# A change to a kernel

A Trainium2 kernel in raw Bass. Each change is traced through the code before it is run; then its result is given, and at the end why.

## The inputs

The reference program's inputs, by name, type and shape:

~~~text
x: float32 [3125, 128]
src: int32 [100000]
dst: int32 [100000]
edge_attr_64: float32 [100000, 64]
L0_gnn_W1a: float32 [128, 256]
L0_gnn_b1a: float32 [256]
L0_gnn_W2a: float32 [256, 256]
L0_gnn_b2a: float32 [256]
L0_gnn_W1b: float32 [256, 256]
L0_gnn_b1b: float32 [256]
L0_gnn_W2b: float32 [256, 128]
L0_gnn_b2b: float32 [128]
L1_gnn_W1: float32 [128, 256]
L1_gnn_att_l1: float32 [4, 64]
L1_gnn_att_r1: float32 [4, 64]
L1_gnn_b1: float32 [256]
L1_gnn_W2: float32 [256, 128]
L1_gnn_att_l2: float32 [4, 32]
L1_gnn_att_r2: float32 [4, 32]
L1_gnn_b2: float32 [128]
L2_gnn_gcn_w: float32 [4, 128, 128]
L2_gnn_gcn_b: float32 [4, 128]
L2_gnn_gru_w_ih: float32 [4, 384, 128]
L2_gnn_gru_w_hh: float32 [4, 384, 128]
L2_gnn_gru_b_ih: float32 [4, 384]
L2_gnn_gru_b_hh: float32 [4, 384]
L3_gnn_W1: float32 [64, 128]
L3_gnn_b1: float32 [128]
L3_gnn_W2: float32 [128, 128]
L3_gnn_b2: float32 [128]
L3_gnn_W3: float32 [128, 128]
L3_gnn_b3: float32 [128]
L3_gnn_W4: float32 [128, 128]
L3_gnn_b4: float32 [128]
~~~

## The kernel

This version passes the check below. Parts that the changes do not touch are left out, as marked.

~~~python
from contextlib import ExitStack
import concourse.bass as bass
from concourse import mybir
P = 128
N_NODES = 3125
NT = -(-N_NODES // P)
NP = NT * P
E = 100000
STEP = 2 * P
NC = -(-E // STEP) * 2
EP = NC * P
PAD_DST = 4095
# ... lines 13 to 23 left out
I32 = mybir.dt.int32
# ... lines 25 to 28 left out
ds = bass.ds
BIG = 1.0e30
ROUND = 8388608.0
def rows(ap, t, n=1):
    return ap[ds(t * P, n * P), :].rearrange("(n p) w -> p n w", p=P)
class Mem:
# ... lines 35 to 40 left out
    def sb(self, name, shape, dt=F32):
        return self.ctx.enter_context(self.nc.sbuf_tensor(name + self.tag, shape, dt))
    def ps(self, name, shape, dt=F32):
        return self.ctx.enter_context(self.nc.psum_tensor(name + self.tag, shape, dt))
    def sem(self, name):
        self.sems.append(self.nc.alloc_semaphore(name + self.tag))
        return self.sems[-1]
# ... lines 48 to 52 left out
def make_constants(nc, K, D):
    with ExitStack() as ctx:
        m = Mem(nc, ctx)
        dst = m.sb("a_dst", [P, NC], I32)
# ... lines 57 to 61 left out
        rowi = m.sb("a_rowi", [1, NT + 1], I32)
        tiles = m.sb("a_tiles", [1, NT + 1])
        pcount = m.ps("a_pcount", [P, NT + 1])
        loaded, ready, counted, summed = (m.sem(f"a_{n}") for n in ("loaded", "ready", "counted", "summed"))
        with nc.Block() as block:
            @block.sync
            def _(sp):
                sp.dma_start(dst[:, :], D["dst_pc"]).then_inc(loaded, 16)
# ... lines 70 to 78 left out
            def _(dve):
# ... lines 80 to 82 left out
                dve.tensor_copy(dstf[:, :], dst[:, :])
                dve.drain()
                for t in range(1, NT + 1):
                    dve.tensor_scalar(junk[:, :], dstf[:, :], float(t * P), 0.0, ALU.is_lt, ALU.add,
# ... lines 87 to 100 left out
                dve.tensor_tensor(row[:, :], row[:, :], tiles[:, :], ALU.add)
# ... lines 102 to 108 left out
def build_counts(nc, K, D):
    BK = -(-NP // BANK)
    with ExitStack() as ctx:
        m = Mem(nc, ctx)
        dst = m.sb("b_dst", [P, NC], I32)
        src = m.sb("b_src", [P, NC], I32)
        dstf = m.sb("b_dstf", [P, NC + 4 * NT])
        srcf = m.sb("b_srcf", [P, NC + 4 * NT])
# ... lines 117 to 123 left out
        loaded, ready, picked, used, closed, moved, diag, stored = (
            m.sem(f"b_{n}") for n in ("loaded", "ready", "picked", "used", "closed", "moved", "diag", "stored"))
        width = [min(BANK, NP - j * BANK) for j in range(BK)]
        def bounds(eng, t):
            lo = eng.value_load(K["bounds"][0:1, ds(t, 1)], min_val=0, max_val=NC // 2 + NT)
            hi = eng.value_load(K["bounds"][0:1, ds(t + 1, 1)], min_val=1, max_val=NC // 2 + NT)
            return lo, hi
        with nc.Block() as block:
            @block.sync
            def _(sp):
                sp.dma_start(dst[:, :], D["dst_pc"]).then_inc(loaded, 16)
                sp.dma_start(src[:, :], D["src_pc"]).then_inc(loaded, 16)
                with sp.Fori(0, NT) as t:
                    sp.wait_ge(diag, t + 1)
                    sp.dma_start(D["counts"][ds(t * P, P), :], arow[:, :]).then_inc(stored, 16)
# ... lines 139 to 144 left out
            def _(dve):
# ... lines 146 to 150 left out
                dve.tensor_copy(dstf[:, 2 * NT:2 * NT + NC], dst[:, :])
                dve.tensor_copy(srcf[:, 2 * NT:2 * NT + NC], src[:, :])
                dve.drain().then_inc(ready, 1)
                with dve.Fori(0, NT) as t:
                    lo, hi = bounds(dve, t)
                    with dve.Fori(lo, hi) as n:
                        for b in range(2):
                            c = dve.snap((n - t + NT) * 2 + b)
                            dve.wait_ge(used, n * 2 + b + 1)
                            dve.tensor_scalar(pick_dst[:, b, :], lane[:, ds(t * P, P)],
                                              dstf[:, ds(c, 1)], None, ALU.is_equal)
                            dve.tensor_scalar(pick_src[:, b, :], lane[:, :],
                                              srcf[:, ds(c, 1)], None, ALU.is_equal).then_inc(picked, 1)
                    dve.wait_ge(moved, (t + 1) * BK + 1)
                    block_ = arow[:, ds(t * P, P)]
                    dve.tensor_tensor(block_, block_, K["identb"][:, :], ALU.add).then_inc(diag, 1)
            @block.scalar
            def _(act):
                act.sem_inc(moved, 1)
                act.sem_inc(stored, 16)
                with act.Fori(0, NT) as t:
# ... lines 172 to 177 left out
            def _(pe):
                pe.wait_ge(ready, 2)
                with pe.Fori(0, NT) as t:
# ... lines 181 to 185 left out
                    with pe.Fori(lo, hi) as n:
# ... lines 187 to 197 left out
def load_counts(nc, K, D, AT, outdeg=None):
    RB = 5
    with ExitStack() as ctx:
# ... lines 201 to 206 left out
        loaded = [m.sem(f"c_loaded{u}") for u in range(GT)]
        ready, turned_in, act_out, dve_out, free = (m.sem(f"c_{n}") for n in ("ready", "turned", "act_out", "dve_out", "free"))
        with nc.Block() as block:
            @block.sync
            def _(sp):
                with sp.Fori(0, NG) as g:
                    for u in range(GT):
                        sp.wait_ge(free, g * GT + u + 1)
                        sp.dma_start(arows[:, u, :], D["counts"][ds((g * GT + u) * P, P), :]).then_inc(loaded[u], 16)
            @block.tensor
            def _(pe):
# ... lines 218 to 220 left out
                with pe.Fori(0, NG) as g:
# ... lines 222 to 241 left out
            def move(eng, copy, first, out, per):
                with eng.Fori(0, NG) as g:
                    for u in range(GT):
                        for r in range(first, 5, 2):
                            eng.wait_ge(turned_in, (g * GT + u) * 5 + r + 1)
                            copy(AT[:, r * RB:(r + 1) * RB, ds((g * GT + u) * P, P)], turned[r][:, :, :]).then_inc(out, 1)
# ... lines 248 to 252 left out
            def _(dve):
# ... lines 254 to 259 left out
                if outdeg is not None:
                    dve.wait_ge(ready, 2)
                    dve.tensor_scalar(outdeg[:, :], pdeg[:, :], -1.0, None, ALU.add)
                    dve.drain()
def split_rows(nc, source, width, parts, scale=None):
    with ExitStack() as ctx:
# ... lines 266 to 268 left out
        loaded = [m.sem(f"s_loaded{b}") for b in range(NB)]
        hi, rest, mid, rest2, lo = (m.sem(f"s_{n}") for n in ("hi", "rest", "mid", "rest2", "lo"))
        with nc.Block() as block:
            @block.sync
            def _(sp):
                for g in range(NG):
                    if g >= NB:
                        sp.wait_ge(lo, g - NB + 1)
                    sp.dma_start(stage[:, g % NB, :, :], rows(source, g * GT, GT)).then_inc(loaded[g % NB], 16)
# ... lines 278 to 291 left out
            def _(dve):
                for g in range(NG):
                    part = [parts[:, k, g * GT:(g + 1) * GT, :] for k in range(SPLIT)]
                    s = stage[:, g % NB, :, :]
                    if scale is not None:
                        dve.wait_ge(loaded[g % NB], 16 * (g // NB + 1))
                        dve.tensor_tensor(s, s, scale[:, g * GT:(g + 1) * GT].unsqueeze(2).broadcast_to([P, GT, width]),
                                          ALU.mult).then_inc(rest, 1)
# ... lines 300 to 305 left out
def sum_neighbours(pe, AT, parts, banks, f, g, half):
    for j in range(NT):
        for k in range(SPLIT):
            mm = pe.matmul(banks, parts[:, k, j, f * P:(f + 1) * P], AT[:, j, ds(g * GW + half * HW, HW)],
                           start=(j == 0 and k == 0), stop=(j == NT - 1 and k == SPLIT - 1))
    return mm
def norm_stats(dve, y, stats, mv, n):
# ... lines 313 to 318 left out
    dve.tensor_scalar(mv[:, 0:n, 1], mv[:, 0:n, 1], 1e-5, None, ALU.add)
    return dve.drain()
def norm_apply(dve, y, mv, n):
    dve.reciprocal(mv[:, 0:n, 1], mv[:, 0:n, 1])
    dve.drain()
    for u in range(n):
        dve.tensor_scalar(y[:, u, :], y[:, u, :], mv[:, u, 0:1], mv[:, u, 1:2], ALU.subtract, ALU.mult)
    return dve.drain()
def gin_conv(nc, K, D, AT, tag, source, fb, w1, b1, w2, b2, ow, target, residual):
    with ExitStack() as ctx:
        m = Mem(nc, ctx)
        parts = m.sb(f"{tag}_parts", [P, SPLIT, NT, fb * P], BF16)
        split_rows(nc, source, fb * P, parts)
# ... lines 332 to 341 left out
        weights, resid, summed, sums_out, hidden, hidden_out, made, taken, var, dev, done, stored = (
            m.sem(f"{tag}_{n}") for n in ("weights", "resid", "summed", "sums_out", "hidden", "hidden_out", "made",
                                          "taken", "var", "dev", "done", "stored"))
        NS = 2 * fb
        with nc.Block() as block:
            @block.sync
            def _(sp):
# ... lines 349 to 353 left out
                with sp.Fori(0, NG) as g:
# ... lines 355 to 358 left out
                    sp.dma_start(rows(target, g * GT, GT), y[:, :, :]).then_inc(stored, 16)
                sp.wait_ge(stored, 16 * NG + 16)
            @block.tensor
            def _(pe):
                pe.wait_ge(weights, 64)
                with pe.Fori(0, NG) as g:
# ... lines 365 to 384 left out
            def _(act):
                act.wait_ge(weights, 64)
                with act.Fori(0, NG) as g:
# ... lines 388 to 396 left out
            def _(dve):
                dve.sem_inc(taken, 1)
                dve.wait_ge(weights, 64)
                with dve.Fori(0, NG) as g:
                    if residual is not None:
                        dve.wait_ge(resid, g * 16 + 16)
                        dve.tensor_tensor(y[:, :, :], y[:, :, :], b2s[:, :].unsqueeze(1).broadcast_to([P, GT, ow]), ALU.add)
# ... lines 404 to 410 left out
                    for u in range(GT):
                        dve.wait_ge(made, g * GT + u + 1)
                        dve.tensor_tensor(y[:, u, :], pa[u % 4][:, 0:ow], b2s[:, :] if residual is None else y[:, u, :],
                                          ALU.add).then_inc(taken, 1)
# ... lines 415 to 421 left out
HEADS = 4
# ... lines 423 to 429 left out
def attention(nc, K, D, source, fin, w, att_l, att_r, bias, ch, target, elu):
# ... lines 431 to 434 left out
    with ExitStack() as ctx:
# ... lines 436 to 441 left out
        with ExitStack() as ctx2:
# ... lines 443 to 453 left out
            weights, loaded, turned, xt_out, free, xwt_made, xwt_out, xw_made, xw_out, al_made, al_out, ones_in, ar_made = (
                m2.sem(f"t_{n}") for n in ("weights", "loaded", "turned", "xt_out", "free", "xwt_made", "xwt_out",
                                           "xw_made", "xw_out", "al_made", "al_out", "ones_in", "ar_made"))
            NTURN = FB * 2
            with nc.Block() as block:
                @block.sync
                def _(sp):
# ... lines 461 to 464 left out
                    with sp.Fori(0, NG) as g:
                        sp.wait_ge(turned, g * GT * FB + 1)
                        sp.dma_start(x[:, :, :], rows(source, g * GT, GT)).then_inc(loaded, 16)
                @block.tensor
                def _(pe):
# ... lines 470 to 472 left out
                    with pe.Fori(0, NG) as g:
# ... lines 474 to 510 left out
                def _(act):
                    act.sem_inc(xwt_out, 2)
                    with act.Fori(0, NG) as g:
                        for hb in range(HB):
                            for half in range(2):
                                i = hb * 2 + half
                                act.wait_ge(xwt_made, g * 2 * HB + i + 1)
                                act.activation(xwt[:, hb, ds(g * GW + half * HW, HW)], pxt[i % 2][:, 0:HW],
# ... lines 519 to 524 left out
                def _(dve):
# ... lines 526 to 531 left out
                    with dve.Fori(0, NG) as g:
# ... lines 533 to 539 left out
                        for u in range(GT):
                            dve.wait_ge(xw_made, g * GT + u + 2)
                            dve.tensor_copy(xw[:, ds(g * GT + u, 1), :, 0:ch],
# ... lines 543 to 558 left out
        (loaded, query_in, scored, sigmoid, maxed, exps, weighted, turned, turned_out, applied, taken,
         low, low_exp, done, stored, act_passed, pool_passed, sp_passed) = (
            m.sem(f"t_{n}") for n in ("loaded", "query_in", "scored", "sigmoid", "maxed", "exps",
                                      "weighted", "turned", "turned_out", "applied", "taken", "low", "low_exp", "done",
                                      "stored", "act_passed", "pool_passed", "sp_passed"))
        def stages(eng, rounds, early, score, apply, weigh, finish, settle):
            def panels(t, last):
                for h in range(HEADS):
                    ahead = None if last and h + 3 >= HEADS else (t + (h + 3) // HEADS, (h + 3) % HEADS)
                    rounds((t, h), ahead, None if last else (t + 1, h))
# ... lines 569 to 572 left out
                    if ahead:
                        score(*ahead)
# ... lines 575 to 585 left out
            with eng.Fori(0, NT - 1) as t:
# ... lines 587 to 599 left out
        with nc.Block() as block:
            @block.sync
            def _(sp):
                sp.sem_inc(loaded, 16)
                def load(t):
# ... lines 605 to 609 left out
                    sp.dma_start(counts[:, ds(slot, 1), :],
                                 D["counts"][ds(row, P), :].rearrange("p (o s) -> p o s", o=1)).then_inc(loaded, 16)
                def store(t):
                    sp.wait_ge(done, t + 2)
                    sp.dma_start(target[ds(t * P, P), :], out[:, :]).then_inc(stored, 16)
                load(0)
                with sp.Fori(0, NT - 1) as t:
# ... lines 617 to 621 left out
            def _(pool):
                def weigh(t, h):
# ... lines 624 to 626 left out
                    pool.tensor_tensor(panel[h][:, :], panel[h][:, :],
                                       counts[:, ds(t % 2, 1), :].rearrange("p o s -> p (o s)"), ALU.mult).then_inc(weighted, 1)
# ... lines 629 to 668 left out
            def _(act):
                act.sem_inc(sigmoid, 2)
                act.sem_inc(turned_out, 2)
                def take_query(t, h):
                    hb = h // per
                    act.activation(query[:, h % 2, :].unsqueeze(1), xwt[:, hb:hb + 1, ds(t * P, P)],
# ... lines 675 to 708 left out
            def _(dve):
# ... lines 710 to 716 left out
                def score(t, h):
                    n = t * HEADS + h
                    if h == 0:
                        dve.wait_ge(loaded, t * 16 + 32)
                        dve.tensor_scalar(absent[:, :], counts[:, ds(t % 2, 1), :].rearrange("p o s -> p (o s)"),
                                          0.0, -BIG, ALU.is_equal, ALU.mult)
                    dve.wait_ge(sigmoid, n * ROUNDS + ROUNDS + 2)
                    dve.scalar_tensor_tensor(out=panel[h][:, :], in0=al[:, h, :],
                                             scalar=ar[:, ds(t, 1), h:h + 1].rearrange("p o h -> p (o h)"),
                                             in1=panel[h][:, :], op0=ALU.add, op1=ALU.mult)
                    dve.drain()
                    dve.tensor_tensor_reduce(panel[h][:, :], panel[h][:, :], absent[:, :], 1.0, -FAR, ALU.add, ALU.max,
                                             top[:, h, 0:1])
                    dve.drain()
                    dve.scalar_tensor_tensor(out=panel[h][:, :], in0=panel[h][:, :], scalar=0.2, in1=panel[h][:, :],
                                             op0=ALU.mult, op1=ALU.max)
                    dve.scalar_tensor_tensor(out=top[:, h, 1:2], in0=top[:, h, 0:1], scalar=0.2, in1=top[:, h, 0:1],
                                             op0=ALU.mult, op1=ALU.max)
                    dve.drain()
                    dve.tensor_scalar(top[:, h, 1:2], top[:, h, 1:2], -1.0, None, ALU.mult).then_inc(maxed, 1)
                def apply(t, h):
# ... lines 738 to 741 left out
                    dve.tensor_scalar(inv[:, h:h + 1], po[h % 2][:, ch:ch + 1], 1e-16, None, ALU.add)
# ... lines 743 to 745 left out
                    dve.scalar_tensor_tensor(out=out[:, h * ch:(h + 1) * ch], in0=po[h % 2][:, 0:ch],
                                             scalar=inv[:, h:h + 1], in1=biasb[:, h * ch:(h + 1) * ch],
                                             op0=ALU.mult, op1=ALU.add).then_inc(taken, 1)
# ... lines 749 to 755 left out
                def settle(t):
                    if elu:
                        dve.wait_ge(low_exp, t + 1)
                        dve.scalar_tensor_tensor(out=out[:, :], in0=neg[:, :], scalar=-1.0, in1=out[:, :],
                                                 op0=ALU.add, op1=ALU.add)
# ... lines 761 to 763 left out
def softmax_norm(nc, K, source, residual, target):
    with ExitStack() as ctx:
# ... lines 766 to 773 left out
        loaded, step, act_step, stored = (m.sem(f"u_{n}") for n in ("loaded", "step", "act_step", "stored"))
        wide = [P, NT, P]
        with nc.Block() as block:
            @block.sync
            def _(sp):
                sp.dma_start(v[:, :, :], source.rearrange("(t p) f -> p t f", p=P)).then_inc(loaded, 16)
                sp.dma_start(x[:, :, :], residual.rearrange("(t p) f -> p t f", p=P)).then_inc(loaded, 16)
                sp.wait_ge(step, 4)
                sp.dma_start(target.rearrange("(t p) f -> p t f", p=P), x[:, :, :]).then_inc(stored, 16)
                sp.wait_ge(stored, 16)
            @block.scalar
            def _(act):
                act.wait_ge(step, 1)
                act.activation(e[:, :, :], v[:, :, :], ACT.Exp).then_inc(act_step, 1)
                act.wait_ge(step, 2)
                act.activation(total[:, :], total[:, :], ACT.Ln).then_inc(act_step, 1)
                act.wait_ge(step, 3)
                act.activation(mv[:, :, 1], mv[:, :, 1], ACT.Sqrt).then_inc(act_step, 1)
            @block.vector
            def _(dve):
# ... lines 794 to 797 left out
                dve.drain().then_inc(step, 1)
                dve.tensor_tensor(x[:, :, :], x[:, :, :], v[:, :, :], ALU.add)
                dve.wait_ge(act_step, 1)
                dve.tensor_reduce(total[:, :], e[:, :, :], AX_X, ALU.add)
                dve.drain().then_inc(step, 1)
# ... lines 803 to 805 left out
                norm_stats(dve, x, stats, mv, NT).then_inc(step, 1)
                dve.wait_ge(act_step, 3)
                norm_apply(dve, x, mv, NT).then_inc(step, 1)
GATES = 3
def gru_degrees(nc, K, AT, outdeg, from_scale, to_scale):
    Q = NP // SC
    with ExitStack() as ctx:
# ... lines 813 to 815 left out
        ready, made, moved, clipped, rooted = (m.sem(f"d_{n}") for n in ("ready", "made", "moved", "clipped", "rooted"))
# ... lines 817 to 848 left out
def gru_block(nc, K, D, AT, b, source, from_scale, to_scale, parts, target, residual):
    split_rows(nc, source, P, parts, from_scale)
    with ExitStack() as ctx:
# ... lines 852 to 868 left out
        (weights, biases, sums, sums_out, convs, convs_out, gates, gates_out, mixed, tanned, state, turned, taken,
         resid, var, dev, done, stored) = (
            m.sem(f"r_{n}") for n in ("weights", "biases", "sums", "sums_out", "convs", "convs_out", "gates",
# ... lines 872 to 874 left out
        with nc.Block() as block:
            @block.sync
            def _(sp):
# ... lines 878 to 883 left out
                with sp.Fori(0, NG) as g:
# ... lines 885 to 888 left out
                    sp.dma_start(rows(target, g * GT, GT), y[:, :, :]).then_inc(stored, 16)
                sp.wait_ge(stored, 16 * NG + 16)
            @block.tensor
            def _(pe):
                pe.sem_inc(turned, 1)
                pe.wait_ge(weights, 80)
                with pe.Fori(0, NG) as g:
# ... lines 896 to 911 left out
            def _(act):
                act.wait_ge(biases, 1)
                with act.Fori(0, NG) as g:
                    for i in range(2):
                        act.wait_ge(convs, g * 2 + i + 1)
                        act.activation(conv[:, halves[i]], pg[2][i][:, 0:HW], ACT.Identity, bias=bg[:, 0:1]).then_inc(convs_out, 1)
                    for i in range(2):
                        act.wait_ge(gates, g * 6 + i + 1)
                        act.activation(reset[:, halves[i]], pg[0][i][:, 0:HW], ACT.Sigmoid, bias=brz[:, 0:1]).then_inc(gates_out, 1)
                    for i in range(2):
                        act.wait_ge(gates, g * 6 + 3 + i)
                        act.activation(keep[:, halves[i]], pg[1][i][:, 0:HW], ACT.Sigmoid, bias=brz[:, 1:2], scale=-1.0).then_inc(gates_out, 1)
                    act.wait_ge(mixed, g * 2 + 2)
                    act.activation(cand[:, :], cand[:, :], ACT.Tanh, bias=bi[:, 2:3]).then_inc(tanned, 1)
                    if residual is not None:
                        act.wait_ge(var, g + 1)
                        act.activation(mv[:, :, 1], mv[:, :, 1], ACT.Sqrt).then_inc(dev, 1)
            @block.vector
            def _(dve):
                dve.sem_inc(taken, 1)
                dve.wait_ge(weights, 80)
                dve.tensor_tensor(brz[:, :], bi[:, 0:2], bh[:, 0:2], ALU.add)
                dve.drain()
                dve.tensor_scalar(brz[:, 1:2], brz[:, 1:2], -1.0, None, ALU.mult)
                dve.drain().then_inc(biases, 1)
                with dve.Fori(0, NG) as g:
                    for i in range(2):
                        dve.wait_ge(sums, g * 2 + i + 1)
                        dve.tensor_tensor(summed[:, halves[i]], pa[i][:, 0:HW], to_scale[:, ds(g * GW + i * HW, HW)],
                                          ALU.mult).then_inc(sums_out, 1)
                    dve.drain()
                    dve.wait_ge(turned, g * GT + 1)
                    for i in range(2):
                        dve.wait_ge(gates_out, g * 4 + i + 1)
                        dve.wait_ge(gates, g * 6 + 5 + i)
                        dve.scalar_tensor_tensor(out=cand[:, halves[i]], in0=reset[:, halves[i]], scalar=bh[:, 2:3],
                                                 in1=pg[2][i][:, 0:HW], op0=ALU.mult, op1=ALU.add).then_inc(mixed, 1)
                    dve.wait_ge(gates_out, g * 4 + 4)
                    dve.wait_ge(tanned, g + 1)
                    dve.scalar_tensor_tensor(out=cand[:, :], in0=cand[:, :], scalar=0.0, in1=keep[:, :],
                                             op0=ALU.max, op1=ALU.mult).then_inc(state, 1)
                    if residual is None:
                        dve.wait_ge(stored, g * 16 + 16)
                    else:
                        dve.wait_ge(resid, g * 16 + 16)
                    for u in range(GT):
                        if u in (0, 4):
                            dve.wait_ge(turned, g * GT + min(u + 4, GT) + 1)
                        result = pa[u // 4][:, u % 4 * P:(u % 4 + 1) * P]
                        if residual is None:
                            dve.tensor_copy(y[:, u, :], result).then_inc(taken, 1)
                        else:
                            dve.tensor_tensor(y[:, u, :], result, y[:, u, :], ALU.add).then_inc(taken, 1)
                    if residual is not None:
                        dve.drain()
                        norm_stats(dve, y, stats, mv, GT).then_inc(var, 1)
                        dve.wait_ge(dev, g + 1)
                        norm_apply(dve, y, mv, GT)
                    dve.drain()
                    dve.sem_inc(done, 1)
RBF = 64
SUB = 4
STEPS = -(-NC // SUB)
NCS = STEPS * SUB
def edge_messages(nc, K, D, source):
    with ExitStack() as ctx:
        m = Mem(nc, ctx)
        W = SUB * P
        src = m.sb("e_src", [P, NCS], I32)
        dst = m.sb("e_dst", [P, NCS], I32)
        dump = m.sb("e_dump", [P, 1])
        before = m.sb("e_before", [P, P])
        zeros = m.sb("e_zeros", [P, NT + 1, P])
        w1 = m.sb("e_w1", [RBF, P])
        w2 = m.sb("e_w2", [P, P])
        b1 = m.sb("e_b1", [P, 1])
        b2 = m.sb("e_b2", [P, P])
        rbf = m.sb("e_rbf", [P, SUB, RBF])
        rbft = m.sb("e_rbft", [RBF, W])
        hid = m.sb("e_hid", [P, W])
        gate = m.sb("e_gate", [P, W])
        src_row = m.sb("e_src_row", [P, 2, W], I32)
# ... lines 994 to 1004 stand in the diff
        tables, ready, zeroed, passed, sp_passed, pe_passed = (
            m.sem(f"e_{n}") for n in ("tables", "ready", "zeroed", "passed", "sp_passed", "pe_passed"))
        (edges, turned, turned_out, hids, gated, hid_out, filt, filt_out, nears, sames, targets, msgs, merges,
# ... lines 1008 to 1015 stand in the diff
                sp.sem_inc(edges, 16)
                sp.dma_start(src[:, :], D["src_pc2"]).then_inc(tables, 16)
                sp.dma_start(dst[:, :], D["dst_pc2"]).then_inc(tables, 16)
                sp.dma_start(w1[:, :], D["e_W1"]).then_inc(tables, 16)
                sp.dma_start(w2[:, :], D["e_W2"]).then_inc(tables, 16)
                sp.dma_start(b1[:, :], D["e_b1"]).then_inc(tables, 16)
                sp.dma_start(b2[:, :], D["e_b2"].partition_broadcast(P)).then_inc(tables, 16)
                with sp.Fori(0, STEPS) as i:
                    slot, row = sp.snap(i % 2), sp.snap(i * W)
                    sp.wait_ge(edges, i * 32 + 16)
                    sp.sem_inc(sp_passed, 1)
                    sp.wait_ge(turned, i + 1)
                    sp.wait_ge(sames, i + 1)
                    sp.sem_inc(sp_passed, 1)
                    sp.dma_start(rbf[:, :, :],
                                 D["edge_attr"][ds(row, W), :].rearrange("(u p) r -> p u r", p=P)).then_inc(edges, 16)
                    sp.dma_start(src_row[:, ds(slot, 1), :].rearrange("p o e -> p (o e)"),
                                 D["src_row"][0:1, ds(row, W)].broadcast_to([P, W])).then_inc(edges, 16)
            @block.gpsimd
            def _(pool):
                pool.iota(dump[:, :], pattern=[[0, 1]], base=NP, channel_multiplier=1,
                          allow_small_or_imprecise_dtypes=True).then_inc(ready, 1)
                pool.memset(before[:, :], 1.0).then_inc(ready, 1)
                pool.wait_ge(ready, 2)
                pool.affine_select(out=before[:, :], in_=before[:, :], compare_op=ALU.is_gt, fill=0.0, base=0,
                                   pattern=[[-1, P]], channel_multiplier=1).then_inc(ready, 1)
# ... lines 1042 to 1067 stand in the diff
            def _(pe):
                pe.sem_inc(turned, 1)
                pe.sem_inc(hids, 1)
                pe.sem_inc(filt, 1)
                pe.sem_inc(merges, 1)
                pe.wait_ge(tables, 96)
                with pe.Fori(0, STEPS) as i:
                    pe.wait_ge(edges, i * 32 + 48)
                    pe.wait_ge(turned_out, i + 1)
                    pe.sem_inc(pe_passed, 1)
                    for u in range(SUB):
                        mm = pe.transpose(pt[0:RBF, u * P:(u + 1) * P],
                                          rbf[:, u, :], K["identf"][:, :])
                    mm.then_inc(turned, 1)
                    pe.wait_ge(turned_out, i + 2)
                    pe.wait_ge(hid_out, i + 1)
                    pe.matmul(ph[:, :], w1[:, :], rbft[:, :], start=True, stop=True).then_inc(hids, 1)
                    pe.wait_ge(hid_out, i + 2)
                    pe.wait_ge(filt_out, i + 1)
                    for u in range(SUB):
                        mm = pe.matmul(pw[:, u * P:(u + 1) * P], hid[:, u * P:(u + 1) * P], w2[:, :], start=True, stop=True)
                    mm.then_inc(filt, 1)
# ... lines 1090 to 1096 stand in the diff
            def _(act):
                act.sem_inc(turned_out, 1)
                act.sem_inc(hid_out, 1)
                act.sem_inc(merges_out, 1)
                act.wait_ge(tables, 96)
                with act.Fori(0, STEPS) as i:
                    act.wait_ge(hids, i + 1)
                    act.wait_ge(turned, i + 2)
                    act.activation(rbft[:, :], pt[0:RBF, :], ACT.Copy).then_inc(turned_out, 1)
                    act.wait_ge(filt, i + 1)
                    act.wait_ge(hids, i + 2)
                    act.activation(hid[:, :], ph[:, :], ACT.Silu, bias=b1[:, 0:1]).then_inc(hid_out, 1)
                    for u in range(SUB):
                        act.wait_ge(merges, (i + 1) * SUB + 1)
                        act.wait_ge(scattered[u], i * 16 + 16)
                        act.activation(merged[:, u, :], pm[:, u * P:(u + 1) * P], ACT.Copy).then_inc(merges_out, 1)
            @block.vector
            def _(dve):
# ... lines 1115 to 1129 stand in the diff
                    dve.wait_ge(edges, i * 32 + 48)
                    dve.wait_ge(merges, i * SUB + 1)
                    for u in range(SUB):
                        dve.tensor_scalar(same[:, u * P:(u + 1) * P],
                                          src_row[:, ds(i % 2, 1), u * P:(u + 1) * P].rearrange("p o e -> p (o e)"),
                                          srcf[:, u:u + 1], None, ALU.is_equal)
                    dve.drain().then_inc(sames, 1)
                    for u in range(SUB):
                        dve.tensor_tensor_reduce(junk[:, :], same[:, u * P:(u + 1) * P], before[:, :], 1.0, 0.0,
                                                 ALU.mult, ALU.add, earlier[:, u:u + 1])
                        dve.drain()
# ... lines 1141 to 1163 stand in the diff
        w3 = m.sb("n_w3", [P, P])
        w4 = m.sb("n_w4", [P, P])
        b3 = m.sb("n_b3", [P, 1])
        b4 = m.sb("n_b4", [P, P])
        part = m.sb("n_part", [P, SUB, GT, P])
        x = m.sb("n_x", [P, GT, P])
        aggt = m.sb("n_aggt", [P, GW])
        hid = m.sb("n_hid", [P, GW])
        stats = m.sb("n_stats", [P, GT, 6])
        mv = m.sb("n_mv", [P, GT, 2])
        pt = [m.ps(f"n_pt{i}", [P, BANK]) for i in range(2)]
        ph = [m.ps(f"n_ph{i}", [P, BANK]) for i in range(2)]
        po = [m.ps(f"n_po{i}", [P, BANK]) for i in range(2)]
        weights, loaded, x_loaded, added, turned, turned_out, hids, hid_out, outs, var, dev, done, stored, sp_passed = (
            m.sem(f"n_{n}") for n in ("weights", "loaded", "x_loaded", "added", "turned", "turned_out", "hids", "hid_out", "outs",
                                      "var", "dev", "done", "stored", "sp_passed"))
        with nc.Block() as block:
            @block.sync
            def _(sp):
                sp.sem_inc(stored, 16)
                sp.dma_start(w3[:, :], D["e_W3"]).then_inc(weights, 16)
                sp.dma_start(w4[:, :], D["e_W4"]).then_inc(weights, 16)
                sp.dma_start(b3[:, :], D["e_b3"]).then_inc(weights, 16)
                sp.dma_start(b4[:, :], D["e_b4"].partition_broadcast(P)).then_inc(weights, 16)
                with sp.Fori(0, NG) as g:
                    sp.wait_ge(stored, g * 16 + 16)
                    for u in range(SUB):
                        sp.dma_start(part[:, u, :, :], rows(D["acc"][u], g * GT, GT)).then_inc(loaded, 16)
                    sp.dma_start(x[:, :, :], rows(source, g * GT, GT)).then_inc(x_loaded, 16)
                    sp.wait_ge(x_loaded, g * 16 + 16)
                    sp.sem_inc(sp_passed, 1)
                    sp.wait_ge(done, g + 1)
                    sp.dma_start(rows(target, g * GT, GT), x[:, :, :]).then_inc(stored, 16)
                sp.wait_ge(stored, 16 * NG + 16)
            @block.tensor
            def _(pe):
                pe.wait_ge(weights, 64)
                with pe.Fori(0, NG) as g:
                    pe.wait_ge(added, g + 1)
                    for u in range(GT):
                        mm = pe.transpose(pt[u // 4][:, u % 4 * P:(u % 4 + 1) * P], part[:, 0, u, :], K["identf"][:, :])
                    mm.then_inc(turned, 1)
                    pe.wait_ge(turned_out, g + 1)
                    for i in range(2):
                        pe.matmul(ph[i][:, 0:HW], w3[:, :], aggt[:, i * HW:(i + 1) * HW], start=True, stop=True).then_inc(hids, 1)
                    pe.wait_ge(hid_out, g * 2 + 2)
                    for u in range(GT):
                        mm = pe.matmul(po[u // 4][:, u % 4 * P:(u % 4 + 1) * P], hid[:, u * P:(u + 1) * P], w4[:, :],
                                       start=True, stop=True)
                    mm.then_inc(outs, 1)
            @block.scalar
            def _(act):
                act.wait_ge(weights, 64)
                with act.Fori(0, NG) as g:
                    for i in range(2):
                        act.wait_ge(hids, g * 2 + i + 1)
                        act.activation(hid[:, i * HW:(i + 1) * HW], ph[i][:, 0:HW], ACT.Silu, bias=b3[:, 0:1]).then_inc(hid_out, 1)
                    act.wait_ge(var, g + 1)
                    act.activation(mv[:, :, 1], mv[:, :, 1], ACT.Sqrt).then_inc(dev, 1)
            @block.vector
            def _(dve):
                dve.wait_ge(weights, 64)
                with dve.Fori(0, NG) as g:
                    dve.wait_ge(loaded, (g + 1) * SUB * 16)
                    for u in range(1, SUB):
                        dve.tensor_tensor(part[:, 0, :, :], part[:, 0, :, :], part[:, u, :, :], ALU.add)
                        dve.drain()
                    dve.sem_inc(added, 1)
                    dve.wait_ge(x_loaded, g * 16 + 16)
                    dve.tensor_scalar(x[:, :, :], x[:, :, :], 2.0, None, ALU.mult)
                    dve.drain()
                    dve.tensor_tensor(x[:, :, :], x[:, :, :], b4[:, :].unsqueeze(1).broadcast_to([P, GT, P]), ALU.add)
                    dve.wait_ge(turned, g + 1)
                    dve.tensor_copy(aggt[:, 0:4 * P], pt[0][:, :])
                    dve.tensor_copy(aggt[:, 4 * P:GW], pt[1][:, 0:P])
                    dve.drain().then_inc(turned_out, 1)
                    dve.wait_ge(outs, g + 1)
                    for u in range(GT):
                        dve.tensor_tensor(x[:, u, :], x[:, u, :], po[u // 4][:, u % 4 * P:(u % 4 + 1) * P], ALU.add)
                    dve.drain()
# ... lines 1244 to 1247 left out
def gnn_program(nc, D):
# ... lines 1249 to 1260 left out
    with ExitStack() as ctx:
        m = Mem(nc, ctx)
        K = dict(identf=m.sb("identf", [P, P]), identb=m.sb("identb", [P, P], BF16),
                 bounds=m.sb("bounds", [1, NT + 1], I32), first_edge=m.sb("first_edge", [1, NT + 1]))
# ... lines 1265 to 1293 left out
def laid_out(inputs):
# ... lines 1295 to 1315 left out
    src, dst = edges(a["src"], NP - 1, NCS), edges(a["dst"], PAD_DST, NCS)
    out = {
        "x": padded(a["x"], NP),
        "dst_pc": by_chunk(dst[:EP]), "src_pc": by_chunk(src[:EP]),
        "dst_pc2": by_chunk(dst), "src_pc2": by_chunk(src), "src_row": src.reshape(1, -1),
# ... lines 1321 to 1354 left out
~~~

## The check

Each version is built for the chip and then run in the instruction-level simulator with its race detector on. The run must end, and the outputs must be finite and agree with the reference within bounds. A version can fail by a data race, a semaphore race, a deadlock, NaN or inf, wrong values, a read of memory that it has not written, or a refusal by the build. The simulator fills memory that was never written with NaN and refuses most reads of bytes that still belong to an earlier tile. The race detector takes semaphore waits and drains, with what follows from them, as order. Queue order serves between TensorE's matmuls and transposes, except in the row-tile case below; on another engine it does not order a compute instruction's write after an earlier compute instruction's read, whatever the distance. It also counts as data races, when nothing orders them, two engines on one PSUM bank and 32-partition quadrant, reads included; two matmuls from different row tiles of one tiling mode into one bank and quadrant; and two Pool instructions in which different Q7 cores both read or both write the same 16 partitions, the cores being counted from each operand's start partition. A wait on an engine's compute instruction covers its earlier compute instructions. Most reads of SBUF or PSUM bytes last written under another tensor's name are refused, padding included.

## Change 1, to the kernel above

~~~diff
--- before.py
+++ after.py
@@ -994,11 +994,11 @@
         srcf = m.sb("e_srcf", [P, SUB])
         gap = m.sb("e_gap", [P, SUB])
         earlier = m.sb("e_earlier", [P, SUB])
-        target = m.sb("e_target", [P, SUB], I32)
-        near = m.sb("e_near", [P, SUB], I32)
+        target = m.sb("e_target", [P, 2, SUB], I32)
+        near = m.sb("e_near", [P, 2, SUB], I32)
         same = m.sb("e_same", [P, W])
         junk = m.sb("e_junk", [P, P])
-        nodes = m.sb("e_nodes", [P, SUB, P])
+        nodes = m.sb("e_nodes", [P, 2, SUB, P])
         msg = m.sb("e_msg", [P, SUB, P])
         merged = m.sb("e_merged", [P, SUB, P])
         pt, ph, pw, pm = (m.ps(f"e_p{n}", [P, BANK]) for n in "thwm")
@@ -1008,8 +1008,14 @@
          merges_out) = (
             m.sem(f"e_{n}") for n in ("edges", "turned", "turned_out", "hids", "gated", "hid_out", "filt", "filt_out", "nears",
                                       "sames", "targets", "msgs", "merges", "merges_out"))
-        gathered = [m.sem(f"e_gathered{u}") for u in range(SUB)]
+        gathered = [[m.sem(f"e_gathered{s}{u}") for u in range(SUB)] for s in range(2)]
         scattered = [m.sem(f"e_scattered{u}") for u in range(SUB)]
+        def in_pairs(eng, step):
+            with eng.Fori(0, (STEPS - 1) // 2) as j:
+                for s in range(2):
+                    step(j * 2 + s, s, j)
+            if (STEPS - 1) % 2:
+                step(STEPS - 2, 0, STEPS // 2 - 1)
         with nc.Block() as block:
             @block.sync
             def _(sp):
@@ -1042,26 +1048,27 @@
                 pool.wait_ge(zeroed, 1)
                 for u in range(SUB):
                     pool.dma_start(D["acc"][u].rearrange("(t p) f -> p t f", p=P), zeros[:, :, :]).then_inc(scattered[u], 16)
-                def gather(i):
+                def gather(i, s):
                     pool.wait_ge(nears, i + 1)
                     for u in range(SUB):
                         pool.wait_ge(msgs, i * SUB + u + 1)
                         pool.sem_inc(passed, 1)
-                        pool.indirect_dma_start(out=nodes[:, u, :], out_offset=None, in_=source,
-                                                in_offset=bass.IndirectOffsetOnAxis(ap=near[:, u:u + 1], axis=0)).then_inc(gathered[u], 16)
-                def scatter(i):
+                        pool.indirect_dma_start(out=nodes[:, s, u, :], out_offset=None, in_=source,
+                                                in_offset=bass.IndirectOffsetOnAxis(ap=near[:, s, u:u + 1], axis=0)).then_inc(gathered[s][u], 16)
+                def scatter(i, s):
                     pool.wait_ge(targets, i + 1)
                     for u in range(SUB):
                         pool.wait_ge(merges_out, i * SUB + u + 2)
                         pool.wait_ge(scattered[u], i * 16 + 16)
                         pool.sem_inc(passed, 1)
                         pool.indirect_dma_start(out=D["acc"][u], in_=merged[:, u, :], in_offset=None, compute_op=ALU.add,
-                                                out_offset=bass.IndirectOffsetOnAxis(ap=target[:, u:u + 1], axis=0)).then_inc(scattered[u], 16)
-                gather(0)
-                with pool.Fori(0, STEPS - 1) as i:
-                    gather(i + 1)
-                    scatter(i)
-                scatter(STEPS - 1)
+                                                out_offset=bass.IndirectOffsetOnAxis(ap=target[:, s, u:u + 1], axis=0)).then_inc(scattered[u], 16)
+                def ahead(i, s, _):
+                    gather(i + 1, 1 - s)
+                    scatter(i, s)
+                gather(0, 0)
+                in_pairs(pool, ahead)
+                scatter(STEPS - 1, (STEPS - 1) % 2)
                 for u in range(SUB):
                     pool.wait_ge(scattered[u], 16 * STEPS + 16)
             @block.tensor
@@ -1090,7 +1097,7 @@
                     pe.wait_ge(sames, i + 2)
                     pe.wait_ge(merges_out, i * SUB + 1)
                     for u in range(SUB):
-                        pe.wait_ge(msgs, (i + 1) * SUB + u + 1)
+                        pe.wait_ge(msgs, (i + 2) * SUB + u + 1)
                         pe.matmul(pm[:, u * P:(u + 1) * P], same[:, u * P:(u + 1) * P], msg[:, u, :],
                                   start=True, stop=True).then_inc(merges, 1)
             @block.scalar
@@ -1115,15 +1122,15 @@
                 dve.sem_inc(sames, 1)
                 dve.sem_inc(filt_out, 1)
                 dve.memset(zeros[:, :, :], 0.0).then_inc(zeroed, 1)
-                dve.sem_inc(msgs, SUB)
+                dve.sem_inc(msgs, 2 * SUB)
                 dve.wait_ge(tables, 96)
                 dve.tensor_scalar(dst[:, :], dst[:, :], float(NP - 1), None, ALU.min)
                 dve.drain()
-                def near_of(i):
-                    dve.tensor_copy(near[:, :], dst[:, ds(i * SUB, SUB)]).then_inc(nears, 1)
-                near_of(0)
+                def near_of(i, s):
+                    dve.tensor_copy(near[:, s, :], dst[:, ds(i * SUB, SUB)]).then_inc(nears, 1)
+                near_of(0, 0)
                 dve.wait_ge(ready, 3)
-                def step(i):
+                def step(i, s, j):
                     dve.tensor_copy(srcf[:, :], src[:, ds(i * SUB, SUB)])
                     dve.drain()
                     dve.tensor_scalar(gap[:, :], srcf[:, :], dump[:, 0:1], -1.0, ALU.subtract, ALU.mult)
@@ -1141,23 +1148,20 @@
                     dve.scalar_tensor_tensor(out=gap[:, :], in0=earlier[:, :], scalar=0.0, in1=gap[:, :],
                                              op0=ALU.is_gt, op1=ALU.mult)
                     dve.drain()
-                    for u in range(SUB):
-                        dve.wait_ge(scattered[u], i * 16 + 16)
-                    dve.tensor_tensor(target[:, :], gap[:, :], srcf[:, :], ALU.add).then_inc(targets, 1)
+                    dve.wait_ge(merges_out, i * SUB + 1)
+                    dve.tensor_tensor(target[:, s, :], gap[:, :], srcf[:, :], ALU.add).then_inc(targets, 1)
                     dve.wait_ge(filt, i + 2)
                     dve.tensor_tensor(msg[:, :, :], pw[:, :].rearrange("p (u f) -> p u f", u=SUB),
                                       b2[:, :].unsqueeze(1).broadcast_to([P, SUB, P]), ALU.add).then_inc(filt_out, 1)
                     dve.drain()
                     for u in range(SUB):
-                        dve.wait_ge(gathered[u], i * 16 + 16)
-                        dve.tensor_tensor(msg[:, u, :], msg[:, u, :], nodes[:, u, :], ALU.mult).then_inc(msgs, 1)
-                with dve.Fori(0, STEPS - 1) as i:
-                    dve.wait_ge(gathered[SUB - 1], i * 16 + 16)
-                    for u in range(SUB - 1):
-                        dve.wait_ge(gathered[u], i * 16 + 16)
-                    near_of(i + 1)
-                    step(i)
-                step(STEPS - 1)
+                        dve.wait_ge(gathered[s][u], j * 16 + 16)
+                        dve.tensor_tensor(msg[:, u, :], msg[:, u, :], nodes[:, s, u, :], ALU.mult).then_inc(msgs, 1)
+                def prepared(i, s, j):
+                    near_of(i + 1, 1 - s)
+                    step(i, s, j)
+                in_pairs(dve, prepared)
+                step(STEPS - 1, (STEPS - 1) % 2, (STEPS - 1) // 2)
 def node_update(nc, K, D, source, target):
     with ExitStack() as ctx:
         m = Mem(nc, ctx)
~~~

### Trace

1. Hunks in order.
   - `target`, `near` and `nodes` gain a dimension of 2.
   - `gathered` becomes 2 x SUB semaphores; `scattered` stays at 4. The helper `in_pairs` is new.
   - Pool: `gather(i, s)` and `scatter(i, s)` use slot s, and the loop becomes `ahead` run through `in_pairs`.
   - PE: the wait on `msgs` becomes `(i + 2) * SUB + u + 1`.
   - DVE start: `sem_inc(msgs, 2 * SUB)`, and `near_of(i, s)`.
   - DVE step: four waits on `scattered` before the `target` write are replaced by `wait_ge(merges_out, i * SUB + 1)`. The wait on `gathered` uses j. The four waits on `gathered` before `near_of(i + 1)` are removed.

2. Loop coverage. E = 100000 and STEP = 256 give NC = 391 * 2 = 782, so STEPS = 196 and STEPS - 1 = 195. `in_pairs` runs j = 0..96, which gives i = 0..193 with s = i % 2. Since 195 % 2 is 1, it adds `step(194, 0, 97)`, because 196 // 2 - 1 = 97. The last calls are `scatter(195, 1)` and `step(195, 1, 97)`, where 195 // 2 = 97. Every i from 0 to 195 occurs once, with s = i % 2 and j = i // 2.

3. Do the gathers match the slots read? `gather(0, 0)` comes first, then `gather(i + 1, 1 - s)`: i = 0 fills slot 1, i = 1 fills slot 0, and i = 194 fills slot 1 for step 195. The increment lands on `gathered[s][u]`. Slot 1 receives i = 1, 3, ..., 195, which is 98 gathers or 1568. The last wait is 97 * 16 + 16 = 1568. Step 0 waits for 16 on slot 0, step 1 for 16 on slot 1, and step 100 (j = 50) for 816, which is the 51st gather of slot 0. The counts agree.

4. Can a gather overwrite `nodes` that DVE still reads? `msgs` starts at 8, and the multiply of step k, part u, brings it to 8 + 4k + u + 1. `gather(i)` waits for 4i + u + 1, which is reached by step i - 2, part u, the previous reader of that slot and part. Gathers 0 and 1 need at most 8, which the initial increment supplies. At i = 2, u = 0 the value is 9, the first multiply of step 0. That multiply also waited for the older gather's full 16, so two gathers on one `gathered[s][u]` are never in flight together. The mixing of increments that the Trainium skill describes in "DMA: Bandwidth & Descriptors" cannot arise here.

5. PE. The matmul of step i, part u, needs the multiply of the same step and part: 8 + 4i + u + 1 = (i + 2) * 4 + u + 1. That is exactly the new wait. For i = 0, u = 0 it is 9, above the initial 8, so no early start. At i = 195, u = 3 it is 792, and the final total is 8 + 784 = 792.

6. `near`. Are the removed waits missed? `near_of(i + 1, 1 - s)` in step i overwrites the offsets that `gather(i - 1)` read. Step i - 1 on DVE ended with `wait_ge(gathered[s][u], j * 16 + 16)` for all four u, so those DMAs had completed before DVE reached the new copy. For i = 0 the slot is fresh. In the other direction, `nears` becomes i + 2 at `near_of(i + 1)`, and `gather(i + 1)` waits for i + 2. The clamp of `dst` is drained before `near_of(0, 0)`. This closes.

7. `target`. Step i writes slot s, last read by the four DMAs of `scatter(i - 2)`. Does `merges_out >= 4i + 1` imply that they are complete? `merges_out` starts at 1 and the ACT copy of step k, part u, brings it to 1 + 4k + u + 1, so 4i + 1 means all four copies of step i - 1. Each of these sat behind `act.wait_ge(scattered[u], i * 16 + 16)` with i - 1 for i, which is 16i. `scattered[u]` holds 16 after the zeroing and 16 + 16(k + 1) after scatter k, so 16i is exactly scatter i - 2. For i = 2: DVE waits for 9, ACT step 1 waited for 32, and scatter 0 brings 32. The order runs DMA, ACT wait, ACT copy, DVE wait, DVE write, which the detector follows. At i = 0 and i = 1 each slot is first written. The other slot, which `scatter(i - 1)` may still be reading, is a disjoint range.

8. Did the removed `scattered` waits protect anything else in DVE? `msg` and `same` are read by PE matmuls, covered by the still present `dve.wait_ge(merges, i * SUB + 1)`, which means all four matmuls of step i - 1. `srcf` and `gap` are DVE-only, with the drain after the message add standing between the target's read of them and the next step's copy. `merged` is guarded by ACT's own wait: step i needs 16i + 16, which is scatter i - 1. `zeros` is written once, and the zeroing DMAs are waited for by Pool and ACT. DRAM accumulates of one `D["acc"][u]` are kept apart by Pool's `wait_ge(scattered[u], i * 16 + 16)`, which that page requires for accumulating DMAs. Nothing else hung on them.

9. Deadlock. DVE step i needs ACT's merges of step i - 1, which need PE's merges of step i - 1 (DVE has already produced those msgs) and scatter i - 2. On Pool, scatter i - 2 stands behind gather i - 1, which needs `near_of(i - 1)` from step i - 2 and msgs of step i - 3; both are past. Scatter i - 2 itself needs target and merges of step i - 2. On ACT the merges of step i - 1 stand behind its `turned`, `filt` and `hids` waits at i - 1 only, and PE's work for step i comes after. In the tail, gather 195 needs `nears` 196, given at the start of DVE step 194. No ring of waits forms.

10. Semaphore races. `msgs` and `merges_out` each have one incrementing engine, in order. The next increment of `gathered[s][u]` follows a multiply that itself follows the DVE wait for the previous value. The next increment of `scattered[u]` follows `merges_out`, which is past ACT's wait. These waits meet only one history.

11. Operands. `near[:, s, u:u + 1]` is [P, 1], `nodes[:, s, u, :]` is [P, 128], and `target[:, s, :]` is [P, 4] like `gap`. The slot index is a Python number. `i % 2` in `src_row` now acts on `j * 2 + s`, or on plain 194 and 195, and SP used the same slot i % 2. SBUF grows by 2048 + 32 bytes and semaphores by 4; the total over the left-out allocations cannot be formed.

12. The riskiest new access is the DVE write of `target[:, s, :]`, now ordered only through ACT; `act.wait_ge(scattered[u], i * 16 + 16)` closes it together with the new `merges_out` wait. The changed offsets of `msgs` fit both consumers. A small chance remains for resources in unseen lines. The forecast is that the version passes.

Verdict before the run: it passes the check (chance of passing: 90 in 100).

### Result

The version passed the check.

## Why change 1 passed

A near version failed with a semaphore race:

~~~text
SemaphoreRace: DVE (I-11842) waits for semaphore $120 e_gathered0_26 >= 16, which can be met by Pool (I-11428) (incremented it to 16) and also by Pool (I-11464) (incremented it to 32): on hardware the wait may pass after either.
~~~

From that version to this one (the hunks that bear on the fault; 2 others are left out):

~~~diff
--- before.py
+++ after.py
@@ -1009,12 +1009,12 @@
             m.sem(f"e_{n}") for n in ("edges", "turned", "turned_out", "hids", "gated", "hid_out", "filt", "filt_out", "nears",
                                       "sames", "targets", "msgs", "merges", "merges_out"))
-        gathered = [m.sem(f"e_gathered{u}") for u in range(SUB)]
+        gathered = [[m.sem(f"e_gathered{s}{u}") for u in range(SUB)] for s in range(2)]
         scattered = [m.sem(f"e_scattered{u}") for u in range(SUB)]
         def in_pairs(eng, step):
             with eng.Fori(0, (STEPS - 1) // 2) as j:
                 for s in range(2):
-                    step(j * 2 + s, s)
+                    step(j * 2 + s, s, j)
             if (STEPS - 1) % 2:
-                step(STEPS - 2, 0)
+                step(STEPS - 2, 0, STEPS // 2 - 1)
         with nc.Block() as block:
             @block.sync
@@ -1055,5 +1055,5 @@
                         pool.sem_inc(passed, 1)
                         pool.indirect_dma_start(out=nodes[:, s, u, :], out_offset=None, in_=source,
-                                                in_offset=bass.IndirectOffsetOnAxis(ap=near[:, s, u:u + 1], axis=0)).then_inc(gathered[u], 16)
+                                                in_offset=bass.IndirectOffsetOnAxis(ap=near[:, s, u:u + 1], axis=0)).then_inc(gathered[s][u], 16)
                 def scatter(i, s):
                     pool.wait_ge(targets, i + 1)
@@ -1156,11 +1156,11 @@
                     dve.drain()
                     for u in range(SUB):
-                        dve.wait_ge(gathered[u], i * 16 + 16)
+                        dve.wait_ge(gathered[s][u], j * 16 + 16)
                         dve.tensor_tensor(msg[:, u, :], msg[:, u, :], nodes[:, s, u, :], ALU.mult).then_inc(msgs, 1)
-                def prepared(i, s):
+                def prepared(i, s, j):
                     near_of(i + 1, 1 - s)
-                    step(i, s)
+                    step(i, s, j)
                 in_pairs(dve, prepared)
-                step(STEPS - 1, (STEPS - 1) % 2)
+                step(STEPS - 1, (STEPS - 1) % 2, (STEPS - 1) // 2)
 def node_update(nc, K, D, source, target):
     with ExitStack() as ctx:
~~~

The easiest place to break is the completion count of gathers that now run one step ahead. `dve.sem_inc(msgs, 2 * SUB)` starts `msgs` at 8. Gathers 0 and 1 need at most 1 * 4 + 3 + 1 = 8, so both can be in flight before DVE multiplies anything.

In the near version both incremented one `gathered[u]`, and DVE waited there for `i * 16 + 16`. Its run stopped at `e_gathered0 >= 16`, which Pool I-11428 (to 16) and Pool I-11464 (to 32) could each meet. These are likely gathers 0 and 1 of part 0.

The rule is in the message, and the Trainium skill page "DMA: Bandwidth & Descriptors" gives the chip's reason: engine increments of a later DMA can fill the count of an earlier one, so each slot in flight needs its own semaphore.

The passing version has `then_inc(gathered[s][u], 16)` and `dve.wait_ge(gathered[s][u], j * 16 + 16)`. Gather i waits for `msgs` at 4i + u + 1, which is the multiply of step i - 2, part u. That multiply followed the wait for the last gather on the same semaphore, so only one is outstanding. The largest wait, 97 * 16 + 16 = 1568, equals the 98 gathers of slot 1.

The reused `target` slot is closed by `merges_out` at 4i + 1, behind ACT's wait for scatter i - 2.

The trace in hindsight. The forecast was right. Step 4 decided it: it tied the reuse of each `gathered[s][u]` to the multiply two steps earlier, and step 3 matched the counts. Step 7 closed the other new risk, the `target` write ordered only through ACT. The recount gives 196 steps, 98 gathers per slot, a last wait of 1568, a `msgs` total of 792, and 2048 + 32 more bytes of SBUF. Step 11 could not form the memory total because allocations are left out; the result settles that the build accepts it, along with the 4 added semaphores.

To carry over. When double-buffering lets a second DMA start ordered neither after the first one's completion nor after the wait for it, check that each slot has its own completion semaphore, and that its wait counts only the transfers of that slot.
